# A change to a kernel

A Trainium2 kernel in raw Bass. Each change is traced through the code before it is run; then its result is given, and at the end why.

## The inputs

From the reference program:

~~~python
kernel_name = 'mk_vit_tower_cls_d1_tok_img1024_r4_4e689e'
~~~

The reference program's inputs, by name, type and shape:

~~~text
x: float32 [128, 3, 168, 168]
cls_tok: float32 [1, 1, 256]
L0_tok_pixel_masks: float32 [4, 1, 168, 168]
L0_tok_conv_w: float32 [256, 3, 14, 14]
L0_tok_class_emb: float32 [256]
L0_tok_la_ln_q_g: float32 [256]
L0_tok_la_ln_q_b: float32 [256]
L0_tok_la_wq: float32 [256, 256]
L0_tok_la_ln_kv_g: float32 [256]
L0_tok_la_ln_kv_b: float32 [256]
L0_tok_la_wkv: float32 [256, 512]
L0_tok_la_proj_w: float32 [256, 256]
L0_tok_la_proj_b: float32 [256]
L0_tok_ga_ln_q_g: float32 [256]
L0_tok_ga_ln_q_b: float32 [256]
L0_tok_ga_wq: float32 [256, 256]
L0_tok_ga_ln_kv_g: float32 [256]
L0_tok_ga_ln_kv_b: float32 [256]
L0_tok_ga_wkv: float32 [256, 512]
L0_tok_ga_proj_w: float32 [256, 256]
L0_tok_ga_proj_b: float32 [256]
L0_tok_mod_w: float32 [256, 256]
L0_tok_mod_b: float32 [256]
L0_ffn_w_router: float32 [256, 16]
L0_ffn_w_fc: float32 [16, 256, 128]
L0_ffn_w_gate: float32 [16, 256, 128]
L0_ffn_w_proj: float32 [16, 128, 256]
~~~

## The kernel

This version passes the check below. Parts that the changes do not touch are left out, as marked.

~~~python
from contextlib import ExitStack
import concourse.bass as bass
from concourse import mybir
F32 = mybir.dt.float32
I32 = mybir.dt.int32
F32R = mybir.dt.float32r
ALU = mybir.AluOpType
ACT = mybir.ActivationFunctionType
AX_X = mybir.AxisListType.X
P = 128
EPS = 1e-5
IMGS, CH, IMG, PS, CS = 128, 3, 168, 14, 3
C = 256
HEADS, DH = 8, 32
SIDE = IMG // PS // CS
WIN = SIDE * SIDE
KEYS = CS * CS
# ... lines 18 to 21 left out
GI = 8
NG = IMGS // GI
GW = GI * WIN
# ... lines 25 to 34 stand in the diff
R = TI * TOK
NT = -(-IMGS // TI)
# ... lines 37 to 45 left out
def tower(nc, a, out):
    with ExitStack() as ctx:
        stack = ctx
        def sb(name, shape, dt=F32):
            return stack.enter_context(nc.sbuf_tensor(name, shape, dt))
        def sem(name):
            return ctx.enter_context(nc.semaphore(name))
        scratch = nc.dram_tensor("tower_rows", [IMGS * TOK, C], F32, kind="Internal").ap()
# ... lines 54 to 60 stand in the diff
        earlier = sb("earlier", [P, R])
        neg_mask = sb("neg_mask", [P, R])
        rank_w = sb("rank_w", [P, E])
        proj = sb("proj", [P, 2, C])
        gproj = sb("gproj", [P, 2, C])
# ... lines 66 to 68 left out
        KEPT_ROWS = ("mod_b", "class_emb", "ga_proj_b")
        rows = {n: sb("row_" + n, [P, C]) for n in KEPT_ROWS}
        gv_bias = sb("gv_bias", [P, 2])
# ... lines 72 to 86 stand in the diff
        x_hi = sb("x_hi", [P, KFULL + 1, GT], F32R)
        x_lo = sb("x_lo", [P, KFULL + 1, GT], F32R)
        w_hi = sb("w_hi", [P, KFULL + 1, C], F32R)
        w_lo = sb("w_lo", [P, KFULL + 1, C], F32R)
        wq = sb("wq", [P, 2, C])
# ... lines 92 to 98 stand in the diff
        red_sum = sb("red_sum", [P, 2, 2, P])
# ... lines 100 to 113 stand in the diff
            w_conv = sb("w_conv", [P, KFULL + 1, C])
            wkv = sb("wkv", [P, 2, 2 * C])
            gwkv = sb("gwkv", [P, 2, 2 * C])
            gwq = sb("gwq", [P, 2, C])
            gwk_fold = sb("gwk_fold", [P, 2, C])
            gq_block = sb("gq_block", [P, 2, HEADS])
# ... lines 120 to 130 stand in the diff
        w_fc = sb("w_fc", [P, E, 2, H])
        w_proj = sb("w_proj", [P, E, C])
# ... lines 133 to 155 left out
        ps = ctx.enter_context(nc.psum_tensor("ps", [P, 8, 512], F32))
        masks_made = sem("masks_made")
        weights_in = sem("weights_in")
        w_split = sem("w_split")
        raw_in = [sem(f"raw_in_{j}") for j in range(NB)]
        hi_made = sem("hi_made")
        lo_made = sem("lo_made")
        conv_done = sem("conv_done")
        conv_moved = sem("conv_moved")
        pe_front, pe_main, pe_tail = sem("pe_front"), sem("pe_main"), sem("pe_tail")
        act_front, act_main, act_tail = sem("act_front"), sem("act_main"), sem("act_tail")
        dve_front, dve_main, dve_tail = sem("dve_front"), sem("dve_main"), sem("dve_tail")
        red_made = sem("red_made")
        tok_turned, tok_moved = sem("tok_turned"), sem("tok_moved")
        ctx_done, ctx_moved = sem("ctx_done"), sem("ctx_moved")
        group_kept = sem("group_kept")
# ... lines 172 to 178 stand in the diff
        rows_turned, rows_moved = sem("rows_turned"), sem("rows_moved")
        sums_done, sums_masked, max_found = sem("sums_done"), sem("sums_masked"), sem("max_found")
        exped, inverted, weighted = sem("exped"), sem("inverted"), sem("weighted")
        mixed, added = sem("mixed"), sem("added")
        logits_done, logits_moved = sem("logits_done"), sem("logits_moved")
        p2v = sem("p2v")
        gate_exp, ranked = sem("gate_exp"), sem("ranked")
        disp_made, disp_done, disp_moved = sem("disp_made"), sem("disp_done"), sem("disp_moved")
        up_done, silu_done, hid_done = sem("up_done"), sem("silu_done"), sem("hid_done")
        down_done, down_moved = sem("down_done"), sem("down_moved")
        comb_made, outs_turned, comb_moved = sem("comb_made"), sem("outs_turned"), sem("comb_moved")
        outs_moved, y_done, y_made = sem("outs_moved"), sem("y_done"), sem("y_made")
        out_sem = [sem("out_even"), sem("out_odd")]
# ... lines 192 to 209 stand in the diff
        QHAT_DONE = SQ_DONE + 1 + NR + 3
        GQ_DONE = QHAT_DONE + HEADS
# ... lines 212 to 214 left out
        W_DMAS = 2 + 8 + len(KEPT_ROWS) + len(SETUP_ROWS) + 1
        LN2_DONE = 2 * NT + 4 * (1 + NR) + 2 * NT + 1 + NR
# ... lines 217 to 222 stand in the diff
                c, n = BLKS[j]
                if not isinstance(g, int) or g >= 1:
                    sp.wait_ge(lo_made, g * NB - NB + j + 1)
# ... lines 226 to 230 left out
            def store(g):
                sp.wait_ge(dve_tail, g * DT + PATCHED)
                sp.dma_start(scratch_img[bass.ds(g * GI, GI), 1:1 + WIN, :], patch[:, :]).then_inc(patch_out, 16)
            for j in range(NB):
                load(0, j)
            sp.dma_start(scratch_img[:, 0:1, :], a["cls_tok"].broadcast_to([IMGS, 1, C])).then_inc(cls_tok_out, 16)
# ... lines 237 to 243 left out
            for g in range(NG - 3, NG + 1):
                store(g - 1)
                if g == NG - 1:
                    sp.wait_ge(conv_done, NG * 2 * NB)
# ... lines 248 to 253 left out
            sp.wait_ge(patch_out, 16 * NG)
            sp.dma_start(scratch_img[:, 1 + WIN, :], patch[:, :]).then_inc(cls_out, 16)
# ... lines 256 to 269 left out
        def _(pool):
            pool.memset(ident[:, :], 0.0).then_inc(masks_made, 1)
# ... lines 272 to 275 left out
            n = 7
            pool.wait_ge(masks_made, n)
# ... lines 278 to 284 stand in the diff
                                   pattern=pat, channel_multiplier=1).then_inc(masks_made, 1)
                n += 1
# ... lines 287 to 293 left out
            pool.tensor_scalar(neg_mask[:, :], same_seq[:, :], -1.0, NEG, ALU.add, ALU.mult).then_inc(masks_made, 1)
# ... lines 295 to 298 left out
            def split_lo(g, j):
                c, n = BLKS[j]
                pool.wait_ge(hi_made, g * NB + j + 1)
                pool.tensor_tensor(x_lo[:, 0:KFULL, c:c + n], x_raw[:, 0:KFULL, c:c + n],
                                   x_hi[:, 0:KFULL, c:c + n].bitcast(F32), ALU.subtract)
                pool.tensor_tensor(x_lo[0:KREST, KFULL, c:c + n], x_raw[0:KREST, KFULL, c:c + n],
                                   x_hi[0:KREST, KFULL, c:c + n].bitcast(F32), ALU.subtract).then_inc(lo_made, 1)
# ... lines 306 to 313 left out
        def _(act):
# ... lines 315 to 325 left out
            def split_hi(g, j):
                c, n = BLKS[j]
                act.wait_ge(raw_in[j], g * 32 + 32)
                if not isinstance(g, int) or g >= 1:
                    act.wait_ge(conv_done, g * 2 * NB - 2 * NB + 2 * j + 2)
# ... lines 331 to 333 left out
            def conv_move(g, slot, n):
                c, w = BLKS[n // 2]
                act.wait_ge(conv_done, g * 2 * NB + n + 1)
                act.activation(pe_t[:, slot, n % 2, c:c + w], ps[:, n % 2, 0:w], ACT.Copy).then_inc(conv_moved, 1)
            def front(g):
                act.wait_ge(pe_front, g * PF + 2)
# ... lines 340 to 343 left out
                act.wait_ge(pe_front, g * PF + 3)
                act.activation(q_t[:, :, :], ps[:, 2, 0:C], ACT.Copy).then_inc(act_front, 1)
                act.wait_ge(pe_front, g * PF + 4)
# ... lines 347 to 350 left out
            def tail_a(g):
                act.wait_ge(pe_tail, g * PT + 2)
                for m in range(2):
# ... lines 354 to 391 stand in the diff
                for m in range(2):
                    act.activation(agg_t[:, m, :], ps[:, 6, P * m:P * m + P], ACT.Identity,
# ... lines 394 to 409 left out
            body(NG - 2, 0, split=False)
            body(NG - 1, 1, nxt=False)
            tail_a(NG - 1)
# ... lines 413 to 421 stand in the diff
                act.activation(nt_t[:, t % 2, :, :], ps[:, t % 2, 0:2 * R], ACT.Copy).then_inc(rows_moved, 1)
            rows_move(0, 0)
# ... lines 424 to 432 left out
            act.activation(logit[0:R, :, :], ps[0:R, 2, 0:NT * E], ACT.Copy).then_inc(logits_moved, 1)
            act.wait_ge(p2v, GATE_MAX)
            act.activation(gt1[0:R, :, :], gt1[0:R, :, :], ACT.Exp).then_inc(gate_exp, 1)
# ... lines 436 to 454 left out
            for t in range(NT):
# ... lines 456 to 458 left out
                act.activation(o_rows[0:EH, t % 2, :, :], ps[0:EH, t % 2, :], ACT.Copy).then_inc(outs_moved, 1)
        @block.tensor
        def _(pe):
# ... lines 462 to 483 left out
            last.then_inc(pre, 1)
# ... lines 485 to 487 left out
            last.then_inc(pre, 1)
# ... lines 489 to 493 left out
            last.then_inc(pre, 1)
# ... lines 495 to 499 left out
            last.then_inc(pre, 1)
            pe.wait_ge(pre_v, SETUP_V)
            pe.wait_ge(w_split, W_SPLIT)
            def conv_part(g, first, count):
                for u in range(first, first + count):
# ... lines 505 to 507 left out
                    if u % (2 * NPR) == 0:
                        pe.wait_ge(lo_made, g * NB + j + 1)
                    if i == 0 and (n >= 2 or not isinstance(g, int) or g >= 1):
                        pe.wait_ge(conv_moved, g * 2 * NB + n - 1)
# ... lines 512 to 515 left out
                    mm = pe.matmul(ps[:, m, 0:w], wt[0:kk, k, P * m:P * m + P], xt[0:kk, k, c:c + w],
                                   start=(i == 0), stop=(i == NPR - 1))
                    if i == NPR - 1:
# ... lines 519 to 525 stand in the diff
            def turn_red_hat(g):
# ... lines 527 to 537 left out
            def query_keys(g):
                pe.wait_ge(act_front, g * AF + 3)
                pe.wait_ge(conv_moved, g * 2 * NB + 2 * NB)
                for m in range(2):
                    for hc in range(2):
                        for j in range(4):
                            o = P * (2 * m + hc)
                            last = pe.matmul(ps[:, j, o:o + P], wk_fold[32 * j:32 * j + 32, hc, P * m:P * m + P],
                                             q_t[32 * j:32 * j + 32, hc, :], start=True, stop=True)
# ... lines 547 to 553 stand in the diff
                        last = pe.matmul(ps[32 * j:32 * j + 32, 6, P * hc:P * hc + P],
                                         wv_fold[:, m, DH * h:DH * h + DH], ctxv[:, m, h, :],
                                         start=(m == 0), stop=(m == 1))
                if hc == 1:
                    last.then_inc(pe_tail, 1)
            def project(g):
                pe.wait_ge(act_tail, g * AT + 2)
                for m in range(2):
                    for hc in range(2):
                        last = pe.matmul(ps[:, 7, P * m:P * m + P], proj[:, hc, P * m:P * m + P], agg_t[:, hc, :],
                                         start=(hc == 0), stop=(hc == 1))
# ... lines 565 to 585 stand in the diff
                def conv(n):
                    nonlocal at
                    if nxt:
                        conv_part(g + 1, at, n)
                        at += n
# ... lines 591 to 653 stand in the diff
            queries(0)
# ... lines 655 to 658 left out
                body(2 * r + 2, 0)
# ... lines 660 to 680 stand in the diff
                if i or t >= 2:
# ... lines 682 to 778 left out
        def _(dve):
            def rsqrt(step, settled, v, y, n):
                p = v.shape[0]
                a, b = newton[0:p, 0, 0:n], newton[0:p, 1, 0:n]
                step(dve.tensor_scalar(a.bitcast(I32), v.bitcast(I32), 1, None, ALU.logical_shift_right))
                settled()
                step(dve.tensor_scalar(y.bitcast(I32), a.bitcast(I32), -1.0, float(0x5f3759df), ALU.mult, ALU.add))
                for _ in range(3):
                    settled()
                    step(dve.tensor_tensor(a, y, y, ALU.mult))
                    settled()
                    step(dve.scalar_tensor_tensor(out=b, in0=a, scalar=-0.5, in1=v, op0=ALU.mult, op1=ALU.mult))
                    settled()
                    step(dve.scalar_tensor_tensor(out=y, in0=b, scalar=1.5, in1=y, op0=ALU.add, op1=ALU.mult))
            made = 0
            def first(ins):
                nonlocal made
                made += 1
                ins.then_inc(pre_v, 1)
# ... lines 798 to 833 left out
            first(dve.tensor_scalar(small[:, 2:4], cols["class_emb"][:, :], small[:, 0:1], None, ALU.subtract))
# ... lines 835 to 849 left out
            for h in range(HEADS):
                j, hc = h % 4, h // 4
# ... lines 852 to 857 left out
            first(dve.tensor_tensor(rows["class_emb"][:, :], rows["class_emb"][:, :], rows["ga_proj_b"][:, :], ALU.add))
# ... lines 859 to 867 left out
            def window_sums(g, slot, n):
                c, w = BLKS[n // 2]
                dve.wait_ge(conv_moved, g * 2 * NB + n + 1)
# ... lines 871 to 873 left out
            def front(g):
                n = 0
                def step(ins):
                    nonlocal n
                    n += 1
                    ins.then_inc(dve_front, 1)
                def settled():
                    dve.wait_ge(dve_front, g * DF + n)
                dve.wait_ge(pe_front, g * PF + 1)
# ... lines 883 to 891 left out
                dve.wait_ge(pe_front, g * PF + 4)
# ... lines 893 to 897 left out
            def tail_step(ins):
                nonlocal tail_n
                tail_n += 1
                ins.then_inc(dve_tail, 1)
            def tail_local(g, slot):
                nonlocal tail_n
                tail_n = 0
                dve.wait_ge(act_tail, g * AT + 4)
                tail_step(dve.scalar_tensor_tensor(out=lo_t[:, :, :], in0=red_sum[:, slot, :, :], scalar=1.0 / KEYS,
                                                   in1=lo_part[:, :, :], op0=ALU.mult, op1=ALU.add))
            def tail_stats(g):
                dve.wait_ge(pe_tail, g * PT + 3)
                tail_step(dve.bn_stats(st6[:, 1, :], ps[:, 6, C:2 * C]))
                settled = lambda: dve.wait_ge(dve_tail, g * DT + tail_n)
                settled()
                variance(tail_step, settled, st6[:, 1, :], EPS, lo_var[:, bass.ds(g, 1)], var[:, 8:16])
                dve.wait_ge(pe_tail, g * PT + 4)
                if not isinstance(g, int) or g >= 1:
# ... lines 916 to 924 stand in the diff
                def step(ins):
                    nonlocal n
                    n += 1
                    ins.then_inc(dve_main, 1)
                def settled():
                    dve.wait_ge(dve_main, g * DM + n)
# ... lines 931 to 1000 stand in the diff
                if nxt:
# ... lines 1002 to 1008 left out
                body(2 * r + 2, 0)
# ... lines 1010 to 1045 stand in the diff
                n2 += 1
                ins.then_inc(p2v, 1)
            def settled():
                dve.wait_ge(p2v, n2)
            def normal_all(i):
                for lot in range(4) if i == 0 else (4,):
# ... lines 1052 to 1067 left out
                    for t in tiles:
                        dve.tensor_scalar(n_rows[0:R, t, :], h_rows[0:R, t, :], row_mv[0:R, t, 0:1],
                                          gcol[0:R, t:t + 1], ALU.subtract, ALU.mult).then_inc(rows_normal, 1)
# ... lines 1071 to 1219 left out
~~~

## The check

Each version is built for the chip and then run in the instruction-level simulator with its race detector on. The run must end, and the outputs must be finite and agree with the reference within bounds. A version can fail by a data race, a semaphore race, a deadlock, NaN or inf, wrong values, a read of memory that it has not written, or a refusal by the build. The simulator fills memory that was never written with NaN and refuses most reads of bytes that still belong to an earlier tile.

## Change 1, to the kernel above

~~~diff
--- before.py
+++ after.py
@@ -25,10 +25,14 @@
 GT = GW * KEYS
 BLKS = ((0, 44 * KEYS), (44 * KEYS, 42 * KEYS), (86 * KEYS, 42 * KEYS))
 NB = len(BLKS)
-MAXB = max(n for _, n in BLKS)
 NPR = 3 * (KFULL + 1)
-HALF = 8 * KEYS
-NH = GT // HALF
+CONV_C, CONV_D = 36, 22
+TW = P // KEYS
+TT = TW * KEYS
+NTT = -(-GW // TW)
+W0 = [min(TW * t, GW - TW) for t in range(NTT)]
+TH = NTT * HEADS
+QUADS = [range(i, min(i + 4, NTT)) for i in range(0, NTT, 4)]
 SCALE = C ** -0.5
 TOK = WIN + 2
 TI = 7
@@ -54,7 +58,7 @@
         scratch_img = scratch.rearrange("(b t) c -> b t c", t=TOK)
         ident = sb("ident", [P, P])
         mean_ones = sb("mean_ones", [P, P])
-        own_window = sb("own_window", [P, 8])
+        own_window = sb("own_window", [P, TW])
         own_image = sb("own_image", [P, GI])
         own_seq = sb("own_seq", [P, TI])
         same_seq = sb("same_seq", [P, R])
@@ -72,15 +76,16 @@
         small = sb("small", [P, 16])
         newton = sb("newton", [P, 2, 32])
         var = sb("var", [P, 32])
-        gv_all = sb("gv_all", [P, NG, C])
+        lo_all = sb("lo_all", [P, NG, C])
+        gwv_fold = sb("gwv_fold", [P, 2, C])
         gs_all = sb("gs_all", [P, NG, HEADS])
         lo_var = sb("lo_var", [P, NG])
         lo_rstd = sb("lo_rstd", [P, NG])
         s_mat = sb("s_mat", [P, P])
         agg_t = sb("agg_t", [P, 2, P])
         patch = sb("patch", [P, C])
-        soft_max = sb("soft_max", [P, 8])
-        soft_sum = sb("soft_sum", [P, 8])
+        soft_max = sb("soft_max", [P, TW])
+        soft_sum = sb("soft_sum", [P, TW])
         stack = ctx.enter_context(ExitStack())
         phase1 = stack
         x_raw = sb("x_raw", [P, KFULL + 1, GT])
@@ -92,7 +97,6 @@
         mod_w = sb("mod_w", [P, 2, C])
         wk_fold = sb("wk_fold", [P, 2, C])
         wv_fold = sb("wv_fold", [P, 2, C])
-        gwv_fold = sb("gwv_fold", [P, 2, C])
         v_bias = sb("v_bias", [P, 2])
         gqk = sb("gqk", [P, 2, HEADS])
         pe_t = sb("pe_t", [P, 2, 2, GT])
@@ -100,14 +104,14 @@
         red_hat = sb("red_hat", [P, C])
         red_hat_t = sb("red_hat_t", [P, 2, P])
         q_t = sb("q_t", [P, 2, P])
-        stats = sb("stats", [P, NH, 6])
-        tmp16 = sb("tmp16", [P, 3, NH])
-        rstd = sb("rstd", [P, NH])
+        stats = sb("stats", [P, NTT, 6])
+        tok_var = sb("tok_var", [P, 3, NTT])
+        rstd = sb("rstd", [P, NTT])
         st6 = sb("st6", [P, 2, 6])
         mv = sb("mv", [P, 2])
-        score = sb("score", [P, NH, HEADS])
-        soft = sb("soft", [P, 8, KEYS])
-        attn = sb("attn", [P, NH, HEADS])
+        score = sb("score", [P, NTT, HEADS])
+        soft = sb("soft", [P, TW, KEYS])
+        attn = sb("attn", [P, NTT, HEADS])
         lo_t = sb("lo_t", [P, 2, P])
         lo_part = sb("lo_part", [P, 2, P])
         with ExitStack() as stack:
@@ -120,11 +124,11 @@
             SETUP_ROWS = ("la_ln_kv_g", "ga_ln_kv_g")
             rows.update({n: sb("row_" + n, [P, C]) for n in SETUP_ROWS})
         stack = phase1
-        tok = sb("tok", [P, NH, C])
+        tok = sb("tok", [P, NTT, C])
         qk = sb("qk", [P, 2, HEADS, P])
         ctxv = sb("ctxv", [P, 2, HEADS, P])
-        masked = sb("masked", [P, NH * HEADS, 8])
-        spread = sb("spread", [P, NH * HEADS, 8])
+        masked = sb("masked", [P, 2, 4 * HEADS, TW])
+        spread = sb("spread", [P, TH, TW])
         phase1.close()
         stack = ctx
         w_gate = sb("w_gate", [P, E, 2, H])
@@ -172,7 +176,7 @@
         patch_out = sem("patch_out")
         cls_tok_out, cls_out = sem("cls_tok_out"), sem("cls_out")
         pre, pre_v = sem("pre"), sem("pre_v")
-        cls_exp, cls_gathered = sem("cls_exp"), sem("cls_gathered")
+        cls_exp, cls_moved, cls_gathered = sem("cls_exp"), sem("cls_moved"), sem("cls_gathered")
         ffn_in, pad_zero = sem("ffn_in"), sem("pad_zero")
         h_in = [sem(f"h_in_{i}") for i in range(4)]
         rows_normal = sem("rows_normal")
@@ -192,18 +196,20 @@
         block = ctx.enter_context(nc.Block())
         def mpn(ap):
             return ap.rearrange("(m p) n -> p m n", p=P)
+        LASTW = GW - W0[-2]
+        CTX_FILLS = ((0, 0), (0, 1), (0, 2), (1, 0), (1, 1))
         NR = 11
-        PF, PM, PT = 4, 4, 6
+        PF, PM, PT = 4, 5, 5
         AF, AM, AT = 5, 1, 4
         RED_HAT = 1 + 5 + NR + 1
         DF = RED_HAT + 2
-        RSTD = NH + 5 + NR
-        SCORED = RSTD + 5
+        QUAD0 = 4 * 2 + 1
+        SCORED = NTT + 2 * len(QUADS) + 5 + NR + 1
         SUBTRACTED = SCORED + 2
         SOFTMAXED = SUBTRACTED + 3
         SPREAD = SOFTMAXED + 2
         DM = SPREAD
-        LOCAL, LO_STATS, PATCHED = 1, 2, 7
+        LOCAL, PATCHED = 1, 7
         DT = 8
         W_SPLIT = 4
         SQ_DONE = 4 + 2 * 5 + 2 + 2 + 3
@@ -217,6 +223,11 @@
         GATE_MAX = LN2_DONE + 2
         HOT_DONE = GATE_MAX + 4 + 5 + 1 + 5
         H_LOTS = (0, 5, 10, 15, NT)
+        def cls_ctx_move(move, k, *args):
+            move(ctxv[:, k // 2, :, 64 * (k % 2):64 * (k % 2) + 64].rearrange("p h (g b) -> p g h b", b=GI),
+                 ps[:, 1 + k, :].rearrange("p (g h b) -> p g h b", g=NG // 2, h=HEADS), *args).then_inc(cls_moved, 1)
+        cls_spread = spread[:, :, :].rearrange("p a w -> p (a w)")[:, 0:NG * HEADS * GI]\
+            .rearrange("p (a b) -> p a b", b=GI)
         @block.sync
         def _(sp):
             def load(g, j):
@@ -278,7 +289,7 @@
             pool.affine_select(out=ident[:, :], in_=ident[:, :], compare_op=ALU.not_equal, fill=1.0, base=0,
                                pattern=[[-1, P]], channel_multiplier=1).then_inc(masks_made, 1)
             n += 1
-            for m, size, pat in ((own_window, KEYS, [[-KEYS, 8]]), (own_image, WIN, [[-WIN, GI]]),
+            for m, size, pat in ((own_window, KEYS, [[-KEYS, TW]]), (own_image, WIN, [[-WIN, GI]]),
                                  (own_seq, TOK, [[-TOK, TI]]), (same_seq, TOK, [[-TOK, TI], [0, TOK]])):
                 up = [[-s, k] for s, k in pat]
                 pool.affine_select(out=m[:, :], in_=m[:, :], compare_op=ALU.is_ge, fill=0.0, base=0,
@@ -354,38 +365,42 @@
                     act.activation(lo_part[:, m, :], ps[:, 7, P * m:P * m + P], ACT.Identity,
                                    bias=cols["la_proj_b"][:, m:m + 1]).then_inc(act_tail, 1)
             def tail_b(g):
-                act.wait_ge(pe_tail, g * PT + 5)
-                act.activation(gv_all[:, bass.ds(g, 1), :], ps[:, 6, 0:C], ACT.Copy).then_inc(group_kept, 1)
+                act.wait_ge(pe_tail, g * PT + 3)
+                act.activation(lo_all[:, bass.ds(g, 1), :], ps[:, 6, C:2 * C], ACT.Copy).then_inc(group_kept, 1)
             def body(g, slot, tail=True, nxt=True, split=True):
                 if tail:
                     tail_a(g - 1)
-                for k in range(NH // 2):
-                    act.wait_ge(tok_turned, g * (NH // 2) + k + 1)
-                    act.activation(tok[0:HALF, 2 * k:2 * k + 2, :], ps[0:HALF, 2 + k % 2, :], ACT.Copy)\
+                for k in range(NTT // 2):
+                    act.wait_ge(tok_turned, g * (NTT // 2) + k + 1)
+                    act.activation(tok[0:TT, 2 * k:2 * k + 2, :], ps[0:TT, 2 + k % 2, :], ACT.Copy)\
                         .then_inc(tok_moved, 1)
                     if tail and k == 3:
                         tail_b(g - 1)
-                    if nxt and k == 5:
-                        conv_move(g + 1, 1 - slot, 0)
                 if nxt:
+                    conv_move(g + 1, 1 - slot, 0)
                     conv_move(g + 1, 1 - slot, 1)
                     if split:
                         split_hi(g + 2, 0)
                     conv_move(g + 1, 1 - slot, 2)
                 act.wait_ge(dve_main, g * DM + SUBTRACTED)
-                act.activation(soft[:, :, :], soft[:, :, :], ACT.Exp).then_inc(act_main, 1)
+                act.activation(soft[0:TH, :, :], soft[0:TH, :, :], ACT.Exp).then_inc(act_main, 1)
                 if nxt:
                     conv_move(g + 1, 1 - slot, 3)
                     if split:
                         split_hi(g + 2, 1)
                     conv_move(g + 1, 1 - slot, 4)
                     conv_move(g + 1, 1 - slot, 5)
-                for k in range(4):
-                    m, half = k // 2, k % 2
-                    act.wait_ge(ctx_done, g * 4 + k + 1)
-                    act.activation(ctxv[:, m, :, 64 * half:64 * half + 64].rearrange("p h (t w) -> p t h w", w=8),
-                                   ps[:, 4 + k % 2, :].rearrange("p (t h w) -> p t h w", t=8, h=8), ACT.Copy)\
-                        .then_inc(ctx_moved, 1)
+                for k, (m, q) in enumerate(CTX_FILLS):
+                    act.wait_ge(ctx_done, g * len(CTX_FILLS) + k + 1)
+                    n = len(QUADS[q]) * HEADS * TW
+                    if q < 2:
+                        act.activation(ctxv[:, m, :, W0[4 * q]:W0[4 * q] + 4 * TW].rearrange("p h (t w) -> p t h w", w=TW),
+                                       ps[:, 4 + k % 2, 0:n].rearrange("p (t h w) -> p t h w", t=4, h=HEADS), ACT.Copy)\
+                            .then_inc(ctx_moved, 1)
+                    else:
+                        act.activation(ctxv[:, :, :, W0[-2]:GW],
+                                       ps[:, 4 + k % 2, 0:2 * HEADS * LASTW].rearrange("p (m h w) -> p m h w", m=2, h=HEADS),
+                                       ACT.Copy).then_inc(ctx_moved, 1)
                 if nxt:
                     front(g + 1)
                 act.wait_ge(pe_tail, g * PT + 1)
@@ -413,9 +428,12 @@
             tail_b(NG - 1)
             act.wait_ge(pre_v, CLASS_V + 3)
             act.activation(s_mat[:, 0:P], s_mat[:, 0:P], ACT.Exp).then_inc(cls_exp, 1)
-            act.wait_ge(pre, 12)
+            for k in (0, 2):
+                act.wait_ge(pre, 12 + k)
+                cls_ctx_move(act.activation, k, ACT.Copy)
+            act.wait_ge(pre, 16)
             for m in range(2):
-                act.activation(agg_t[:, m, :], ps[:, 1, P * m:P * m + P], ACT.Identity,
+                act.activation(agg_t[:, m, :], ps[:, 5, P * m:P * m + P], ACT.Identity,
                                bias=gv_bias[:, m:m + 1]).then_inc(cls_gathered, 1)
             def rows_move(i, t):
                 act.wait_ge(rows_turned, i * NT + t + 1)
@@ -519,7 +537,8 @@
                         mm.then_inc(conv_done, 1)
             def turn_window_sums(g, slot):
                 pe.wait_ge(red_made, g * 2 * NB + 2 * NB)
-                pe.wait_ge(tok_moved, g * (NH // 2)) if not isinstance(g, int) or g >= 1 else None
+                if not isinstance(g, int) or g >= 1:
+                    pe.wait_ge(tok_moved, g * (NTT // 2))
                 for m in range(2):
                     last = pe.transpose(ps[:, 2, P * m:P * m + P], red_sum[:, slot, m, :], ident[:, :])
                 last.then_inc(pe_front, 1)
@@ -547,7 +566,7 @@
                 last.then_inc(pe_front, 1)
             def gather_values(g, hc):
                 if hc == 0:
-                    pe.wait_ge(ctx_moved, g * 4 + 4)
+                    pe.wait_ge(ctx_moved, g * len(CTX_FILLS) + len(CTX_FILLS))
                 for j in range(4):
                     h = 4 * hc + j
                     for m in range(2):
@@ -565,21 +584,16 @@
                 last.then_inc(pe_tail, 1)
             def local_out(g):
                 pe.wait_ge(dve_tail, g * DT + LOCAL)
+                if not isinstance(g, int) or g >= 1:
+                    pe.wait_ge(group_kept, g)
                 for m in range(2):
                     last = pe.transpose(ps[:, 6, C + P * m:C + P * m + P], lo_t[:, m, :], ident[:, :])
                 last.then_inc(pe_tail, 1)
                 for m in range(2):
                     last = pe.matmul(ps[:, 7, 0:C], lo_t[:, m, :], mod_w[:, m, :], start=(m == 0), stop=(m == 1))
                 last.then_inc(pe_tail, 1)
-            def class_values(g):
-                pe.wait_ge(dve_tail, g * DT + LO_STATS)
-                for m in range(2):
-                    last = pe.matmul(ps[:, 6, 0:C], lo_t[:, m, :], gwv_fold[:, m, :], start=(m == 0), stop=(m == 1))
-                last.then_inc(pe_tail, 1)
-            def class_scores(g):
-                pe.wait_ge(dve_tail, g * DT + PATCHED)
-                for m in range(2):
-                    last = pe.matmul(ps[:, 7, 0:HEADS], lo_t[:, m, :], gqk[:, m, :], start=(m == 0), stop=(m == 1))
+                for m in range(2):
+                    last = pe.matmul(ps[:, 7, C:C + HEADS], lo_t[:, m, :], gqk[:, m, :], start=(m == 0), stop=(m == 1))
                 last.then_inc(pe_tail, 1)
             def body(g, slot, tail=True, nxt=True):
                 at = 0
@@ -591,63 +605,71 @@
                 if tail:
                     project(g - 1)
                 pe.wait_ge(dve_front, g * DF + DF)
-                for k in range(NH // 2):
+                for k in range(NTT // 2):
                     if k >= 2:
-                        pe.wait_ge(tok_moved, g * (NH // 2) + k - 1)
+                        pe.wait_ge(tok_moved, g * (NTT // 2) + k - 1)
                     for t in (2 * k, 2 * k + 1):
                         for m in range(2):
                             o = C * (t % 2) + P * m
-                            last = pe.transpose(ps[0:HALF, 2 + k % 2, o:o + P],
-                                                pe_t[:, slot, m, HALF * t:HALF * t + HALF], ident[:, :])
+                            last = pe.transpose(ps[0:TT, 2 + k % 2, o:o + P],
+                                                pe_t[:, slot, m, KEYS * W0[t]:KEYS * W0[t] + TT], ident[:, :])
                     last.then_inc(tok_turned, 1)
                     if k == 0:
                         pe.wait_ge(act_front, g * AF + AF)
+                    if k == 4:
+                        pe.wait_ge(dve_main, g * DM + QUAD0)
                     for t in (2 * k, 2 * k + 1):
                         for m in range(2):
-                            last = pe.matmul(ps[0:HALF, 4 + t // 8, 64 * (t % 8):64 * (t % 8) + 64],
-                                             pe_t[:, slot, m, HALF * t:HALF * t + HALF], qk[:, m, :, 8 * t:8 * t + 8],
-                                             start=(m == 0), stop=(m == 1))
-                    if k in (3, 7):
+                            o = HEADS * TW * (t % 4)
+                            last = pe.matmul(ps[0:TT, 4 + (t // 4) % 2, o:o + HEADS * TW],
+                                             pe_t[:, slot, m, KEYS * W0[t]:KEYS * W0[t] + TT],
+                                             qk[:, m, :, W0[t]:W0[t] + TW], start=(m == 0), stop=(m == 1))
+                    if k in (1, 3, 4):
                         last.then_inc(pe_main, 1)
-                    conv(3)
-                    if tail and k == 1:
+                    conv(2)
+                    if tail and k == 2:
                         local_out(g - 1)
-                    if tail and k == 3:
-                        class_values(g - 1)
-                    if tail and k == 5:
-                        class_scores(g - 1)
-                conv(24)
+                conv(CONV_C)
                 pe.wait_ge(dve_main, g * DM + SCORED)
-                if tail:
-                    pe.wait_ge(group_kept, g)
-                pe.transpose(ps[:, 6, 0:HALF], score[0:HALF, :, :], ident[0:HALF, 0:HALF]).then_inc(pe_main, 1)
-                conv(21)
+                pe.transpose(ps[0:TH, 6, 0:TT], score[0:TT, :, :], ident[0:TT, 0:TT]).then_inc(pe_main, 1)
+                conv(CONV_D)
                 pe.wait_ge(dve_main, g * DM + SOFTMAXED)
                 if tail:
                     pe.wait_ge(dve_tail, g * DT)
-                pe.transpose(ps[0:HALF, 7, 0:P], soft[:, :, :], ident[:, :]).then_inc(pe_main, 1)
-                conv(21)
+                pe.transpose(ps[0:TT, 7, 0:TH], soft[0:TH, :, :], ident[0:TH, 0:TH]).then_inc(pe_main, 1)
+                conv(2 * NB * NPR - CONV_D - CONV_C - NTT)
                 assert not nxt or at == 2 * NB * NPR, at
                 pe.wait_ge(dve_main, g * DM + SPREAD)
-                pe.wait_ge(tok_moved, g * (NH // 2) + NH // 2)
-                for k in range(4):
-                    m, half = k // 2, k % 2
+                pe.wait_ge(tok_moved, g * (NTT // 2) + NTT // 2)
+                def weigh(dst, m, t, windows):
+                    return pe.matmul(dst, tok[0:TT, t, P * m:P * m + P],
+                                     spread[0:TT, HEADS * t:HEADS * t + HEADS, 0:windows], start=True, stop=True)
+                for k, (m, q) in enumerate(CTX_FILLS):
                     if k >= 2:
-                        pe.wait_ge(ctx_moved, g * 4 + k - 1)
-                    for t in range(8 * half, 8 * half + 8):
-                        last = pe.matmul(ps[:, 4 + k % 2, 64 * (t % 8):64 * (t % 8) + 64],
-                                         tok[0:HALF, t, P * m:P * m + P], spread[0:HALF, 8 * t:8 * t + 8, :],
-                                         start=True, stop=True)
+                        pe.wait_ge(ctx_moved, g * len(CTX_FILLS) + k - 1)
+                    bank = ps[:, 4 + k % 2, :]
+                    if q < 2:
+                        for t in QUADS[q]:
+                            o = HEADS * TW * (t % 4)
+                            last = weigh(bank[:, o:o + HEADS * TW], m, t, TW)
+                    else:
+                        w = W0[-1] - W0[-2]
+                        for m in range(2):
+                            o = HEADS * LASTW * m
+                            both = bank[:, o:o + HEADS * LASTW].rearrange("p (h w) -> p h w", h=HEADS)
+                            weigh(both[:, :, 0:w], m, NTT - 2, w)
+                            last = weigh(both[:, :, w:LASTW], m, NTT - 1, TW)
                     last.then_inc(ctx_done, 1)
-                    if nxt and k == 1:
+                    if nxt and k == 0:
                         turn_window_sums(g + 1, 1 - slot)
                 if nxt:
                     turn_red_hat(g + 1)
                 gather_values(g, 0)
                 if nxt:
                     queries(g + 1)
+                gather_values(g, 1)
+                if nxt:
                     query_keys(g + 1)
-                gather_values(g, 1)
             conv_part(0, 0, 2 * NB * NPR)
             turn_window_sums(0, 0)
             turn_red_hat(0)
@@ -660,21 +682,32 @@
             body(NG - 1, 1, nxt=False)
             project(NG - 1)
             local_out(NG - 1)
-            class_values(NG - 1)
-            class_scores(NG - 1)
             pe.wait_ge(pre_v, CLASS_V + 1)
             pe.transpose(ps[:, 0, 0:P], gs_all[:, :, :], ident[:, :]).then_inc(pre, 1)
             pe.wait_ge(pre_v, CLASS_V + 6)
             pe.transpose(ps[:, 0, P:2 * P], s_mat[:, 0:P], ident[:, :]).then_inc(pre, 1)
             pe.wait_ge(pre_v, CLASS_V + 8)
-            for g in range(NG):
-                for hc in range(2):
-                    last = pe.matmul(ps[:, 1, P * hc + GI * g:P * hc + GI * g + GI],
-                                     gv_all[:, g, P * hc:P * hc + P], own_image[:, :], start=True, stop=True)
+            pe.wait_ge(group_kept, NG)
+            for k in range(4):
+                m = k // 2
+                for i in range(NG // 2):
+                    g = NG // 2 * (k % 2) + i
+                    last = pe.matmul(ps[:, 1 + k, HEADS * GI * i:HEADS * GI * i + HEADS * GI],
+                                     lo_all[:, g, P * m:P * m + P], cls_spread[:, HEADS * g:HEADS * g + HEADS, :],
+                                     start=True, stop=True)
+                last.then_inc(pre, 1)
+            pe.wait_ge(cls_moved, 4)
+            for hc in range(2):
+                for j in range(4):
+                    h = 4 * hc + j
+                    for m in range(2):
+                        last = pe.matmul(ps[32 * j:32 * j + 32, 5, P * hc:P * hc + P],
+                                         gwv_fold[:, m, DH * h:DH * h + DH], ctxv[:, m, h, :],
+                                         start=(m == 0), stop=(m == 1))
             last.then_inc(pre, 1)
             pe.wait_ge(cls_gathered, 2)
             for hc in range(2):
-                last = pe.matmul(ps[:, 2, 0:C], agg_t[:, hc, :], gproj[:, hc, :], start=(hc == 0), stop=(hc == 1))
+                last = pe.matmul(ps[:, 6, 0:C], agg_t[:, hc, :], gproj[:, hc, :], start=(hc == 0), stop=(hc == 1))
             last.then_inc(pre, 1)
             def turn_rows(i, t):
                 pe.wait_ge(rows_normal, i * NT + t + 1)
@@ -916,9 +949,8 @@
                     dve.wait_ge(patch_out, g * 16)
                 tail_step(dve.tensor_tensor(patch[:, :], ps[:, 7, 0:C], rows["mod_b"][:, :], ALU.add))
                 assert tail_n == PATCHED
-            def tail_scores(g):
-                dve.wait_ge(pe_tail, g * PT + 6)
-                tail_step(dve.tensor_copy(gs_all[:, bass.ds(g, 1), :], ps[:, 7, 0:HEADS]))
+                dve.wait_ge(pe_tail, g * PT + 5)
+                tail_step(dve.tensor_copy(gs_all[:, bass.ds(g, 1), :], ps[:, 7, C:C + HEADS]))
                 assert tail_n == DT
             def body(g, slot, tail=True, nxt=True):
                 n = 0
@@ -931,70 +963,81 @@
                 def sums(i):
                     if nxt:
                         window_sums(g + 1, 1 - slot, i)
-                for t in range(NH):
+                made_at = {}
+                def mask(q):
+                    dve.wait_ge(pe_main, g * PM + 1 + q)
+                    a = HEADS * len(QUADS[q])
+                    step(dve.tensor_tensor(masked[0:TT, q % 2, 0:a, :],
+                                           ps[0:TT, 4 + q % 2, 0:a * TW].rearrange("p (a w) -> p a w", w=TW),
+                                           own_window[0:TT, :].unsqueeze(1).broadcast_to([TT, a, TW]), ALU.mult))
+                    made_at[q] = n
+                def reduce(q):
+                    dve.wait_ge(dve_main, g * DM + made_at[q])
+                    a = HEADS * len(QUADS[q])
+                    step(dve.tensor_reduce(score[0:TT, 4 * q:4 * q + len(QUADS[q]), :], masked[0:TT, q % 2, 0:a, :],
+                                           AX_X, ALU.add))
+                for t in range(NTT):
                     if t % 2 == 0:
-                        dve.wait_ge(tok_moved, g * (NH // 2) + t // 2 + 1)
-                    step(dve.bn_stats(stats[0:HALF, t, :], tok[0:HALF, t, :]))
+                        dve.wait_ge(tok_moved, g * (NTT // 2) + t // 2 + 1)
+                    step(dve.bn_stats(stats[0:TT, t, :], tok[0:TT, t, :]))
                     if tail and t == 1:
                         tail_local(g - 1, 1 - slot)
-                    if tail and t == 5:
+                    if t == 3:
+                        mask(0)
+                    if t == 4:
+                        reduce(0)
+                    if tail and t == 6:
                         tail_stats(g - 1)
-                    if tail and t == 11:
-                        tail_scores(g - 1)
-                settled()
-                s = stats[0:HALF, :, :]
-                step(dve.tensor_tensor(tmp16[0:HALF, 0, :], s[:, :, 1], s[:, :, 4], ALU.subtract))
-                step(dve.tensor_tensor(tmp16[0:HALF, 1, :], s[:, :, 2], s[:, :, 5], ALU.add))
-                settled()
-                step(dve.scalar_tensor_tensor(out=tmp16[0:HALF, 2, :], in0=tmp16[0:HALF, 0, :], scalar=C / 4,
-                                              in1=tmp16[0:HALF, 0, :], op0=ALU.mult, op1=ALU.mult))
-                settled()
-                step(dve.tensor_tensor(tmp16[0:HALF, 0, :], tmp16[0:HALF, 1, :], tmp16[0:HALF, 2, :], ALU.add))
-                settled()
-                step(dve.tensor_scalar(tmp16[0:HALF, 1, :], tmp16[0:HALF, 0, :], 1.0 / C, EPS, ALU.mult, ALU.add))
-                settled()
-                rsqrt(step, settled, tmp16[0:HALF, 1, :], rstd[0:HALF, :], NH)
-                assert n == RSTD
-                wmask = own_window[0:HALF, :].unsqueeze(1).broadcast_to([HALF, 64, 8])
-                for b in range(2):
-                    dve.wait_ge(pe_main, g * PM + 1 + b)
-                    step(dve.tensor_tensor(masked[0:HALF, 64 * b:64 * b + 64, :],
-                                           ps[0:HALF, 4 + b, :].rearrange("p (a w) -> p a w", w=8), wmask, ALU.mult))
-                    settled()
-                    step(dve.tensor_reduce(score[0:HALF, 8 * b:8 * b + 8, :], masked[0:HALF, 64 * b:64 * b + 64, :],
-                                           AX_X, ALU.add))
-                settled()
-                by_rstd = rstd[0:HALF, :].unsqueeze(2).broadcast_to([HALF, NH, HEADS])
-                step(dve.tensor_tensor(score[0:HALF, :, :], score[0:HALF, :, :], by_rstd, ALU.mult))
-                assert n == SCORED, n
+                    if t == 7:
+                        mask(1)
+                    if t == 8:
+                        reduce(1)
+                settled()
+                s = stats[0:TT, :, :]
+                v0, v1, v2 = (tok_var[0:TT, i, :] for i in range(3))
+                step(dve.tensor_tensor(v0, s[:, :, 1], s[:, :, 4], ALU.subtract))
+                step(dve.tensor_tensor(v1, s[:, :, 2], s[:, :, 5], ALU.add))
+                mask(2)
+                dve.wait_ge(dve_main, g * DM + made_at[2] - 1)
+                step(dve.scalar_tensor_tensor(out=v2, in0=v0, scalar=C / 4, in1=v0, op0=ALU.mult, op1=ALU.mult))
+                settled()
+                reduce(2)
+                step(dve.tensor_tensor(v0, v1, v2, ALU.add))
+                settled()
+                step(dve.tensor_scalar(v1, v0, 1.0 / C, EPS, ALU.mult, ALU.add))
+                settled()
+                rsqrt(step, settled, v1, rstd[0:TT, :], NTT)
+                settled()
+                by_rstd = rstd[0:TT, :].unsqueeze(2).broadcast_to([TT, NTT, HEADS])
+                step(dve.tensor_tensor(score[0:TT, :, :], score[0:TT, :, :], by_rstd, ALU.mult))
+                assert n == SCORED, (n, SCORED)
                 sums(0)
                 sums(1)
-                dve.wait_ge(pe_main, g * PM + 3)
-                sp_ = ps[:, 6, 0:HALF].rearrange("p (w k) -> p w k", k=KEYS)
-                step(dve.tensor_reduce(soft_max[:, :], sp_, AX_X, ALU.max))
-                settled()
-                step(dve.tensor_tensor(soft[:, :, :], sp_, soft_max[:, :].unsqueeze(2).broadcast_to([P, 8, KEYS]),
-                                       ALU.subtract))
+                dve.wait_ge(pe_main, g * PM + 4)
+                sp_ = ps[0:TH, 6, 0:TT].rearrange("p (w k) -> p w k", k=KEYS)
+                top, total = soft_max[0:TH, :], soft_sum[0:TH, :]
+                per_window = top.unsqueeze(2).broadcast_to([TH, TW, KEYS])
+                step(dve.tensor_reduce(top, sp_, AX_X, ALU.max))
+                settled()
+                step(dve.tensor_tensor(soft[0:TH, :, :], sp_, per_window, ALU.subtract))
                 assert n == SUBTRACTED, n
                 sums(2)
                 dve.wait_ge(act_main, g * AM + 1)
-                step(dve.tensor_reduce(soft_sum[:, :], soft[:, :, :], AX_X, ALU.add))
-                settled()
-                step(dve.reciprocal(soft_max[:, :], soft_sum[:, :]))
-                settled()
-                step(dve.tensor_tensor(soft[:, :, :], soft[:, :, :],
-                                       soft_max[:, :].unsqueeze(2).broadcast_to([P, 8, KEYS]), ALU.mult))
+                step(dve.tensor_reduce(total, soft[0:TH, :, :], AX_X, ALU.add))
+                settled()
+                step(dve.reciprocal(top, total))
+                settled()
+                step(dve.tensor_tensor(soft[0:TH, :, :], soft[0:TH, :, :], per_window, ALU.mult))
                 assert n == SOFTMAXED, n
                 sums(3)
-                dve.wait_ge(pe_main, g * PM + 4)
-                step(dve.tensor_tensor(attn[0:HALF, :, :], ps[0:HALF, 7, 0:P].rearrange("p (t h) -> p t h", h=HEADS),
+                dve.wait_ge(pe_main, g * PM + 5)
+                step(dve.tensor_tensor(attn[0:TT, :, :], ps[0:TT, 7, 0:TH].rearrange("p (t h) -> p t h", h=HEADS),
                                        by_rstd, ALU.mult))
                 settled()
-                step(dve.tensor_tensor(spread[0:HALF, :, :],
-                                       attn[0:HALF, :, :].rearrange("p t h -> p (t h)").unsqueeze(2)
-                                       .broadcast_to([HALF, NH * HEADS, 8]),
-                                       own_window[0:HALF, :].unsqueeze(1).broadcast_to([HALF, NH * HEADS, 8]),
-                                       ALU.mult))
+                step(dve.tensor_tensor(spread[0:TT, :, :],
+                                       attn[0:TT, :, :].rearrange("p t h -> p (t h)").unsqueeze(2)
+                                       .broadcast_to([TT, TH, TW]),
+                                       own_window[0:TT, :].unsqueeze(1).broadcast_to([TT, TH, TW]), ALU.mult))
                 assert n == DM, n
                 sums(4)
                 sums(5)
@@ -1010,36 +1053,38 @@
             body(NG - 1, 1, nxt=False)
             tail_local(NG - 1, 1)
             tail_stats(NG - 1)
-            tail_scores(NG - 1)
             dve.wait_ge(dve_tail, NG * DT)
+            top = soft_max[:, 0:GI]
             rsqrt(first, first_settled, lo_var[:, :], lo_rstd[:, :], NG)
             dve.wait_ge(pre_v, made)
             by_lo = lo_rstd[:, :].unsqueeze(2).broadcast_to([P, NG, HEADS])
             first(dve.tensor_tensor(gs_all[:, :, :], gs_all[:, :, :], by_lo, ALU.mult))
             dve.wait_ge(pre, 10)
             gsp = ps[:, 0, 0:P].rearrange("p (b w) -> p b w", w=WIN)
-            first(dve.tensor_reduce(soft_max[:, :], gsp, AX_X, ALU.max))
+            first(dve.tensor_reduce(top, gsp, AX_X, ALU.max))
             dve.wait_ge(pre_v, made)
             gsm = s_mat[:, 0:P].rearrange("p (b w) -> p b w", w=WIN)
-            first(dve.tensor_tensor(gsm, gsp, soft_max[:, :].unsqueeze(2).broadcast_to([P, GI, WIN]), ALU.subtract))
+            first(dve.tensor_tensor(gsm, gsp, top.unsqueeze(2).broadcast_to([P, GI, WIN]), ALU.subtract))
             dve.wait_ge(cls_exp, 1)
-            first(dve.tensor_reduce(soft_sum[:, :], gsm, AX_X, ALU.add))
+            first(dve.tensor_reduce(soft_sum[:, 0:GI], gsm, AX_X, ALU.add))
             dve.wait_ge(pre_v, made)
-            first(dve.reciprocal(soft_max[:, :], soft_sum[:, :]))
+            first(dve.reciprocal(top, soft_sum[:, 0:GI]))
             dve.wait_ge(pre_v, made)
-            first(dve.tensor_tensor(gsm, gsm, soft_max[:, :].unsqueeze(2).broadcast_to([P, GI, WIN]), ALU.mult))
+            first(dve.tensor_tensor(gsm, gsm, top.unsqueeze(2).broadcast_to([P, GI, WIN]), ALU.mult))
             dve.wait_ge(pre, 11)
             first(dve.tensor_tensor(gs_all[:, :, :], ps[:, 0, P:2 * P].rearrange("p (g h) -> p g h", g=NG), by_lo,
                                     ALU.mult))
             dve.wait_ge(pre_v, made)
-            dve.wait_ge(group_kept, NG)
-            gvh = gv_all[:, :, :].rearrange("p g (h d) -> p (g h) d", d=DH)
-            first(dve.tensor_tensor(gvh, gvh, gs_all[:, :, :].rearrange("p g h -> p (g h)").unsqueeze(2)
-                                    .broadcast_to([P, NG * HEADS, DH]), ALU.mult))
+            first(dve.tensor_tensor(cls_spread, gs_all[:, :, :].rearrange("p g h -> p (g h)").unsqueeze(2)
+                                    .broadcast_to([P, NG * HEADS, GI]),
+                                    own_image[:, :].unsqueeze(1).broadcast_to([P, NG * HEADS, GI]), ALU.mult))
             assert made == CLASS_V + 8
-            dve.wait_ge(pre, 13)
+            for k in (1, 3):
+                dve.wait_ge(pre, 12 + k)
+                cls_ctx_move(dve.tensor_copy, k)
+            dve.wait_ge(pre, 17)
             dve.wait_ge(patch_out, 16 * NG)
-            first(dve.tensor_tensor(patch[:, :], ps[:, 2, 0:C], rows["class_emb"][:, :], ALU.add))
+            first(dve.tensor_tensor(patch[:, :], ps[:, 6, 0:C], rows["class_emb"][:, :], ALU.add))
             n2 = 0
             def step(ins):
                 nonlocal n2
~~~

### Trace

1. Hunks in order.
 - Constants: HALF and NH give way to TW, TT, NTT, W0, TH, QUADS, CONV_C, CONV_D.
 - Buffers: `own_window`, `soft_max`, `soft_sum` become 14 wide; `gv_all` becomes `lo_all`; `gwv_fold` moves from phase1 to the persistent part; `stats`, `score`, `tok`, `masked`, `spread` are reshaped; semaphore `cls_moved` is added.
 - Counts: PM 5, PT 5, QUAD0, SCORED; LO_STATS goes. `cls_ctx_move` and `cls_spread` are new.
 - Pool: mask pattern for `own_window`.
 - ACT: `tail_b` waits for pe_tail +3 and copies bank 6 columns C:2C; five tok moves; five ctx moves; class phase moves banks 1 and 3.
 - PE: `local_out` absorbs the class scores in bank 7 columns C:C+8; `class_values` and `class_scores` go; scores use banks 4/5/4; the class phase uses banks 0 to 6.
 - DVE: mask and reduce by quad; `tail_scores` merges into `tail_stats`; class spread and moves.

2. Tiling. SIDE = 4, WIN = 16, KEYS = 9, GW = 128, GT = 1152. So TW = 14, TT = 126, NTT = 10, W0 = 0, 14, ..., 112, 114, TH = 80, and the quads hold 4, 4, 2 tiles. The last tile reads columns 1026 to 1151, inside GT. Scores take 112 columns per tile, so 448 per bank, within 512. Transposes give 80 and 126 partitions, with ident slices to match.

3. Do overlapped windows count twice? Tile 8 covers 112..125, tile 9 covers 114..127. In fill (0, 2), `w` is 2: tile 8 supplies two columns, tile 9 fourteen at `both[:, :, w:LASTW]`. Each window is written once per head, and `ctxv[:, :, :, W0[-2]:GW]` is [128, 2, 8, 16], matching 256 PSUM columns. No column of `ctxv` is missed.

4. DVE counts. bn_stats 10, mask/reduce 6, variance 5, rsqrt 2 + 9 = 11, product 1: 33, and SCORED = 10 + 6 + 5 + 11 + 1 = 33. Steps run bn 0..3 (4), mask(0) 5, bn4 6, reduce(0) 7, bn5 8, bn6 9. QUAD0 = 9 therefore covers mask(0) before PE reuses bank 4 at k = 4. Can it hang? bn6 needs tok_moved 4, from PE k = 3, and bn8 needs k = 4 transposes, which precede the QUAD0 wait. No cycle. `made_at[2] - 1` covers v0 and v1, and `reduce(2)` waits for mask(2).

5. Convolution budget. Five `conv(2)` give 10, then 36 gives 46, 22 gives 68, 22 gives 90 = 2 * 3 * 15. At u = 45, conv_moved 2 comes from moves placed before the SUBTRACTED wait; at u = 60, move 2 likewise. At u = 75 move 3 follows the exp, which needs no later PE work. The DVE's `sums(3)` needs conv_done 4, reached at u = 59. This closes.

6. Context fills. Fill 2 waits for ctx_moved 1, fill 3 for 2, fill 4 for 3; `gather_values` waits for 5. Banks 4 and 5 are free at SPREAD, since the masks precede it. The early `turn_window_sums` needs `sums(5)`, which needs only conv moves that ACT issues before ctx moves. `query_keys` after the second gather feeds `front(g + 1)`, and the gather needs from that front only the two increments that `queries(g + 1)`, ahead of it on PE, waits for.

7. Class phase. `pre` runs 10, 11, 12..15, 16, 17, as the waits expect. `cls_moved` receives increments from two engines, but the only wait is for 4, all of them. `cls_spread` needs 1024 of 1120 elements. `lo_all` is guarded by `wait_ge(group_kept, NG)`, `ctxv` by `wait_ge(cls_moved, 4)`. Each moved bank has one reader. Columns (g, h, b) land at image g * 8 + b, and the per-head product with `gwv_fold` gives the old aggregate.

8. `ctxv` and `spread` lie in phase1, which the FFN tensors reuse. The named sizes before `ctxv` sum beyond 125 KB, while `w_gate` begins at the phase1 base. The loads and the pad memset are in left-out lines, as are E and H, so this stays undecided and carries no verdict. Persistent growth is about 2.1 KB, with `tok` shrinking by 6 KB; the full total cannot be formed.

9. Tail, bank 6. After the transposes into `ps[:, 6, C + ...]` PE raises pe_tail to +3. DVE then runs `bn_stats(..., ps[:, 6, C:2 * C])`, and ACT, now also at +3, copies the same columns. Previously ACT waited for +5, and the increment behind that followed LO_STATS. Is there now an order between these two? ACT's copy follows its k = 3 tok move; DVE's t = 6 waits for that same move, then reads. Neither waits for the other. The Trainium skill's PSUM page says two engines on one bank and quadrant collide, reads against reads included.

10. Does a later wait keep bank 6 safe from writes? `local_out(g)` waits `group_kept, g`, and the score transpose follows SCORED, whose bn8 needs tok_moved 5, after `tail_b` on ACT's FIFO. Those closures concern PE overwrites, not step 9.

11. Tail, bank 7. PE now issues, with no wait between, `ps[:, 7, 0:C]` (pe_tail +4) and then `ps[:, 7, C:C + HEADS]` (pe_tail +5). DVE waits only for +4 and reads `ps[:, 7, 0:C]` into `patch`; its wait for +5 comes after that read. Is the second pair of matmuls ordered with the read? PE's increment +4 belongs to the first pair, and in-order completion says nothing about the later pair. The deleted `class_scores` waited for PATCHED before it touched bank 7. Column ranges are disjoint (0..255 against 256..263), yet the bank and all four quadrants are shared. The PSUM page's rule is to guard by bank and quadrant, not address. For g - 1 = 0 at body(1): +4 is 4, +5 is 5, and nothing in `variance` waits for 5. The conflict is unordered in every group.

12. Is it likely to coincide? The two matmuls are 8 columns wide and DVE has a variance chain first, so on a plain schedule they finish earlier; an ordering check would flag it, a byte-only one would not. Bank 6 readers coincide more readily but write nothing.

13. Weighing: indices, counts, deadlock and values close. The remaining faults are the lost bank orderings: a PE write against a DVE read in bank 7, and ACT against DVE reads in bank 6, both from removing waits that had kept them apart. The forecast is a race report on a PSUM bank, with a real chance that the detector looks at bytes alone and the version goes through.

Verdict before the run: it fails with a data race (chance of passing: 48 in 100).

### Result

The version failed with a data race.

~~~text
PsumBankConflict: PSUM bank conflict (core 0): DVE READ(ps) and the earlier Activation READ(ps) both use PSUM bank 6, partitions 0-31, and nothing orders them: the earlier instruction is Activation instruction #76 and engine DVE is only synchronized with Activation instructions through #75.
Prior Instruction I-467 : ACT Activation out=[dt.float32@lo_all_set:R[Activation_tmp_465][[4096, 128], [1, 256]]] in=[dt.float32@ps_set+3328:[[4096, 128], [1, 256]], 0, 1, 0] func=ActivationFunctionType.Copy  update:S[group_kept]++1
Current Instruction I-3469 : DVE BNStats wait:S[pe_tail]>=R[DVE_tmp_3466] out=[dt.float32@st6_set+6:[[12, 128], [1, 6]]] in=[dt.float32@ps_set+3328:[[4096, 128], [1, 256]]]  update:S[dve_tail]++1
~~~

## Trying a fix

Step 9 found it: Activation #76 (I-467, `lo_all`) and DVE BNStats I-3469 both read `ps` bank 6 after pe_tail +3; DVE is synchronized only through #75. ACT must wait for the statistics. Step 11's bank 7 slip also needs mending: DVE must wait for +5 before `patch`.

~~~diff
--- before.py
+++ after.py
@@ -210,5 +210,5 @@
         SPREAD = SOFTMAXED + 2
         DM = SPREAD
-        LOCAL, PATCHED = 1, 7
+        LOCAL, LO_STATS, PATCHED = 1, 2, 7
         DT = 8
         W_SPLIT = 4
@@ -367,4 +367,5 @@
             def tail_b(g):
                 act.wait_ge(pe_tail, g * PT + 3)
+                act.wait_ge(dve_tail, g * DT + LO_STATS)
                 act.activation(lo_all[:, bass.ds(g, 1), :], ps[:, 6, C:2 * C], ACT.Copy).then_inc(group_kept, 1)
             def body(g, slot, tail=True, nxt=True, split=True):
@@ -945,10 +946,9 @@
                 settled()
                 variance(tail_step, settled, st6[:, 1, :], EPS, lo_var[:, bass.ds(g, 1)], var[:, 8:16])
-                dve.wait_ge(pe_tail, g * PT + 4)
+                dve.wait_ge(pe_tail, g * PT + 5)
                 if not isinstance(g, int) or g >= 1:
                     dve.wait_ge(patch_out, g * 16)
                 tail_step(dve.tensor_tensor(patch[:, :], ps[:, 7, 0:C], rows["mod_b"][:, :], ALU.add))
                 assert tail_n == PATCHED
-                dve.wait_ge(pe_tail, g * PT + 5)
                 tail_step(dve.tensor_copy(gs_all[:, bass.ds(g, 1), :], ps[:, 7, C:C + HEADS]))
                 assert tail_n == DT
~~~

`tail_local` and `bn_stats` are tail steps 1 and 2, so `LO_STATS` puts the DVE read before ACT's copy. ACT has already issued the k = 3 tok move that DVE's t = 6 needs, so no cycle forms. Waiting for +5 orders both bank 7 matmul pairs before either DVE read, and no count changes. The remaining risk is the class phase or the reuse of phase1 memory in left-out lines, which the first report may have hidden. Chance of passing: 80 in 100.

The patched version passed the check.

The pass confirms that the tail reads of bank 6 are now ordered; the patched version was not run on a chip. The patch cures the fault and keeps every part of the change. It gives up the overlap of ACT's copy with `bn_stats`. The kept wait for pe_tail +3 in `tail_b` is covered by `LO_STATS`. The wait for +5 before `patch` adds order in the last group alone, and no run tested it alone.

## Why change 1 failed

The deciding rule is on the Trainium skill's PSUM page: two engines may not use one bank and quadrant at once, reads included.

In the earlier kernel ACT's `tail_b` waited for pe_tail +5, raised by `class_values` after its own wait for `LO_STATS`, so the statistics read came first.

A chip would be harmed whenever the reads overlap: the page measured ScalarE and VectorE reads together raising the error and mostly returning wrong data. This kernel on a chip: not run.

The trace in hindsight. The forecast was right, and step 9 decided it. Step 11 is false where it calls the bank 7 conflict "unordered in every group". Inside `body`, `local_out(g - 1)` comes at PE's k = 2, before the k = 3 transposes that raise tok_turned to 4. ACT's k = 3 move waits for that, and DVE's t = 6 step waits for that move before `tail_stats(g - 1)`, so both matmul pairs are finished before DVE reads `ps[:, 7, 0:C]`.

The last group's tail, where `local_out(NG - 1)` and `tail_stats(NG - 1)` stand outside `body`, lacks that order. There the bank 7 conflict was a second fault, which the failing run did not report. The patched version does not have it, because DVE waits for +5 before its first bank 7 read.

The result settles step 12's doubt in part: the checker objects to two reads of one bank, so it goes beyond write overlap. Step 12's timing and step 13's chance of a byte-only detector were guesses. Step 5's trips rested partly on left-out loop lines, and step 8 stayed undecided over left-out lines.

To carry over. When a change moves a PSUM read or write to an earlier semaphore value, or drops a wait before it, list every other engine's access to that bank and quadrant, reads too, and find the chain of waits that orders each pair. Follow it through other engines, and again for the groups handled outside the loop body.
